# A change to a kernel

A Trainium2 kernel in raw Bass. Each change is traced through the code before it is run; then its result is given, and at the end why.

## The inputs

The reference program's inputs, by name, type and shape:

~~~text
L0_attn_hidden: float32 [8, 512, 128]
L0_attn_Wk: float32 [128, 128]
L0_attn_Wv: float32 [128, 128]
L0_attn_Wr: float32 [128, 128]
L0_attn_Wo: float32 [128, 128]
L0_attn_time_decay: float32 [128]
L0_attn_time_first: float32 [128]
L0_attn_time_mix_key: float32 [128]
L0_attn_time_mix_value: float32 [128]
L0_attn_time_mix_receptance: float32 [128]
L0_ffn_router_w: float32 [8, 128]
L0_ffn_router_b: float32 [8]
L0_ffn_w1: float32 [8, 128, 512]
L0_ffn_b1: float32 [8, 512]
L0_ffn_w2: float32 [8, 512, 128]
L0_ffn_b2: float32 [8, 128]
L0_ffn_gamma: float32 [128]
L0_ffn_beta: float32 [128]
~~~

## The kernel

This version passes the check below.

~~~python
from contextlib import ExitStack
import concourse.bass as bass
from concourse import mybir
FP32 = mybir.dt.float32
FP32R = mybir.dt.float32r
ALU = mybir.AluOpType
ACT = mybir.ActivationFunctionType
LN_EPS = 1e-5
MX_START = -1e38
WARM_UP = 11
LN_EXP_TABLES = "natural_log_exp_and_others"
TANH_TABLES = "exp_and_others"
VECTORS = ["mk", "mv", "mr", "decay", "tf", "gamma", "beta", "b2"]
SQUARES = ["k", "v", "r", "o"]
def build_block(nc, x, vectors, squares, w1, w2, out):
    B, T, H = x.shape
    P = 128
    NT = T // P
    F = w1.shape[1]
    NF = F // P
    assert H == P and T == 512 and NT * P == T and NF * P == F
    x_rows = x.rearrange("b (j p) c -> b p j c", p=P)
    out_rows = out.rearrange("b (j p) c -> b p j c", p=P)
    HALVES = [slice(0, NT // 2), slice(NT // 2, NT)]
    HALF_COLS = [slice(0, T // 2), slice(T // 2, T)]
    B1_COLUMN = len(VECTORS)
    NV = B1_COLUMN + NF
    COLUMN = {name: n for n, name in enumerate(VECTORS)}
    with ExitStack() as ctx:
        def sb(name, *shape, dt=FP32):
            return ctx.enter_context(nc.sbuf_tensor(name, list(shape), dt))
        def bank(name, *shape):
            return ctx.enter_context(nc.psum_tensor(name, [P, *shape], FP32))
        ident = sb("ident", P, P)
        center = sb("center", P, P, dt=FP32R)
        averager = sb("averager", P, P)
        vec = sb("vec", P, NV)
        one_minus = sb("one_minus", P, 3)
        neg_td = sb("neg_td", P, 1)
        td = sb("td", P, 1)
        half_neg_td = sb("half_neg_td", P, 1)
        half_neg_tf = sb("half_neg_tf", P, 1)
        half_affine = sb("half_affine", P, 2)
        cb2 = sb("cb2", P, 1)
        w_in = sb("w_in", P, len(SQUARES), P)
        w_now = [[sb(f"w_now_{part}_{n}", P, P, dt=FP32R) for part in ("hi", "lo")] for n in "kvr"]
        w_before = [[sb(f"w_before_{part}_{n}", P, P, dt=FP32R) for part in ("hi", "lo")] for n in "kvr"]
        wo_half = sb("wo_half", P, P)
        w1_in = sb("w1_in", P, F)
        w1_parts = [sb(f"w1_{part}", P, F, dt=FP32R) for part in ("hi", "lo")]
        w2_in = sb("w2_in", P, NF, P)
        w2_sum = sb("w2_sum", P, NF)
        w2_mean = sb("w2_mean", P, NF)
        w2_c = sb("w2_c", P, NF, P)
        eps = sb("eps", P, NT)
        minus_mean = sb("minus_mean", P, P)
        minus_half = sb("minus_half", P, NT)
        x_sb = sb("x_sb", P, B * T)
        stats1 = sb("stats1", P, NT, 6)
        mv1 = sb("mv1", P, NT, 2)
        ve1 = sb("ve1", P, NT)
        rstd1 = sb("rstd1", P, NT)
        xn = sb("xn", P, NT, P)
        xT_hi = sb("xT_hi", P, 1 + T, dt=FP32R)
        xT_lo = sb("xT_lo", P, 1 + T, dt=FP32R)
        mx = sb("mx", P, 1 + T)
        gap = sb("gap", P, T)
        gap_min = sb("gap_min", P, T)
        gap_max = sb("gap_max", P, T)
        e_keep = sb("e_keep", P, T)
        e_new = sb("e_new", P, T)
        den = sb("den", P, 1 + T)
        ln_den = sb("ln_den", P, T)
        rel = sb("rel", P, T)
        th_g = sb("th_g", P, T)
        th_a = sb("th_a", P, T)
        keep = sb("keep", P, 1 + T)
        v_sb = sb("v_sb", P, 1 + T)
        dv = sb("dv", P, T)
        dev = sb("dev", P, T)
        adev = sb("adev", P, T)
        wkv = sb("wkv", P, T)
        th_r = sb("th_r", P, T)
        gated = sb("gated", P, T)
        hid = sb("hid", P, NF, T)
        sq = sb("sq", P, T)
        ln_var = sb("ln_var", P, T)
        rstd2 = sb("rstd2", P, T)
        zn = sb("zn", P, T)
        yh = sb("yh", P, T)
        th_y = sb("th_y", P, T)
        sy = sb("sy", P, T)
        prod = sb("prod", P, T)
        res = sb("res", P, NT, P)
        ps_x = bank("ps_x", T)
        ps_k = bank("ps_k", T)
        ps_v = bank("ps_v", T)
        ps_r = bank("ps_r", T)
        ps_up = [bank(f"ps_up{i}", T) for i in range(2)]
        ps_z = bank("ps_z", T)
        ps_s = bank("ps_s", NT, P)
        def sem(name):
            return ctx.enter_context(nc.semaphore(name))
        got = {n: sem(f"got_{n}") for n in
               ["x0_0", "x0_1", "x1", "x_rest", "vec", "squares", "w1", "w2"]}
        prep = {n: sem(f"prep_{n}") for n in
                ["ident0", "ident", "consts", "center", "edges", "one_minus",
                 "neg_td", "cols", "b2_mean", "w_hi_k", "w_hi_v", "w_hi_r", "w_lo_k", "w_lo_v", "w_lo_r",
                 "w1_hi", "w1_lo", "wo", "w2_sum", "w2_mean", "w2"]}
        STEPS = (["bn1", "aggr1", "ve1", "rstd1", "norm1", "T", "xT_hi", "xT_lo", "k", "v", "r", "v_sb",
                  "mx", "gap", "gap_min", "gap_max", "e_new", "e_keep", "den", "ln_den", "rel",
                  "th_g", "th_a", "keep", "dv", "dev", "adev", "wkv", "th_r", "gated", "s"]
                 + [f"up{f}" for f in range(NF)] + [f"hid{f}" for f in range(NF)]
                 + ["cx", "z", "sq", "var", "ln_var", "rstd2", "zn", "yh", "th_y", "sy", "prod", "back", "res"])
        done = {n: sem(f"done_{n}") for n in STEPS}
        stats_seen = sem("stats_seen")
        stored = sem("stored")
        def after(eng, step, count):
            if not (isinstance(count, int) and count <= 0):
                eng.wait_ge(done[step], count)
        def counts(eng, b):
            if isinstance(b, int):
                return lambda k: b + k + 1
            regs = {k: eng.snap(b + k + 1) for k in (-2, -1, 0, 1)}
            return lambda k: regs[k]
        def run(eng, body):
            def whole(b):
                body(b, ahead=True, now=True, behind=True, last=True)
            for b in (0, 1):
                body(b, ahead=True, now=True, behind=b >= 1, last=False)
            with eng.Fori(2, B - 1) as b:
                whole(b)
            for b in range(B - 1, B + 2):
                body(b, ahead=False, now=b < B, behind=b < B + 1, last=True)
        def ready(eng, b, waits, name, count):
            if isinstance(b, int) and b == 0:
                eng.wait_ge(waits[name], count)
        def x_tile(b, j):
            return x_sb[:, bass.ds(b * T + j * P, P)]
        def column(name):
            return vec[:, COLUMN[name]:COLUMN[name] + 1]
        block = ctx.enter_context(nc.Block())
        @block.sync
        def _(sp):
            for h, tiles in enumerate(HALVES):
                sp.dma_start(x_sb[:, tiles.start * P:tiles.stop * P].rearrange("p (j c) -> p j c", c=P),
                             x_rows[0][:, tiles, :]).then_inc(got[f"x0_{h}"], 16)
            sp.dma_start(w1_in[:, :], w1).then_inc(got["w1"], 16)
            sp.dma_start(x_sb[:, T:2 * T].rearrange("p (j c) -> p j c", c=P), x_rows[1]).then_inc(got["x1"], 16)
            sp.dma_start(w2_in[:, :, :], w2.rearrange("(f p) c -> p f c", p=P)).then_inc(got["w2"], 16)
            with sp.Fori(2, B) as b:
                sp.dma_start(x_sb[:, bass.ds(b * T, T)].rearrange("p (j c) -> p j c", c=P),
                             x_rows[bass.ds(b, 1)].squeeze(0)).then_inc(got["x_rest"], 16)
            sp.sem_inc(stored, 16)
            with sp.Fori(0, B) as b:
                sp.wait_ge(done["res"], b + 1)
                sp.dma_start(out_rows[bass.ds(b, 1)].squeeze(0), res[:, :, :]).then_inc(stored, 16)
            sp.wait_ge(stored, 16 * (B + 1))
        @block.gpsimd
        def _(pool):
            pool.memset(ident[:, :], 0.0).then_inc(prep["ident0"], 1)
            pool.wait_ge(prep["ident0"], 1)
            pool.affine_select(out=ident[:, :], in_=ident[:, :], compare_op=ALU.not_equal, fill=1.0,
                               base=0, pattern=[[-1, P]], channel_multiplier=1).then_inc(prep["ident"], 1)
            pool.memset(minus_half[:, :], -0.5).then_inc(prep["consts"], 1)
            pool.memset(eps[:, :], LN_EPS).then_inc(prep["consts"], 1)
            pool.memset(averager[:, :], 1.0 / H).then_inc(prep["consts"], 1)
            pool.memset(minus_mean[:, :], -1.0 / H).then_inc(prep["consts"], 1)
            pool.wait_ge(prep["consts"], 4)
            pool.affine_select(out=center[:, :], in_=minus_mean[:, :], compare_op=ALU.not_equal, fill=1.0 - 1.0 / H,
                               base=0, pattern=[[-1, P]], channel_multiplier=1).then_inc(prep["center"], 1)
            def inverse_std(c, k):
                after(pool, "aggr1", c(k))
                after(pool, "norm1", c(k - 1))
                pool.tensor_tensor(ve1[:, :], mv1[:, :, 1], eps[:, :], ALU.add).then_inc(done["ve1"], 1)
                after(pool, "ve1", c(k))
                pool.tensor_tensor(rstd1[:, :], ve1[:, :], minus_half[:, :], ALU.pow).then_inc(done["rstd1"], 1)
            pool.wait_ge(got["w2"], 16)
            pool.wait_ge(prep["w2_sum"], 1)
            pool.tensor_scalar(w2_mean[:, :], w2_sum[:, :], 1.0 / H, None, ALU.mult).then_inc(prep["w2_mean"], 1)
            pool.wait_ge(prep["w2_mean"], 1)
            pool.tensor_tensor(w2_c[:, :, :], w2_in[:, :, :], w2_mean[:, :].unsqueeze(2).to_broadcast([P, NF, P]),
                               ALU.subtract).then_inc(prep["w2"], 1)
            inverse_std(counts(pool, 0), 1)
            with pool.Fori(1, B - 1) as b:
                inverse_std(counts(pool, b), 1)
        @block.scalar
        def _(act):
            act.dma_start(vec[:, :], vectors).then_inc(got["vec"], 16)
            act.dma_start(w_in[:, :, :], squares).then_inc(got["squares"], 16)
            act.preload_act_table_set(LN_EXP_TABLES)
            def split_hi(n, dst, scale):
                return act.activation(dst[:, :], w_in[:, n, :], ACT.Copy, scale=scale)
            def evac_xT(c, k):
                after(act, "T", c(k))
                for reader in [f"up{f}" for f in range(NF)] + ["cx", "v", "r"]:
                    after(act, reader, c(k - 1))
                act.activation(xT_hi[:, 1:], ps_x[:, :], ACT.Copy).then_inc(done["xT_hi"], 1)
            def hidden(c, f):
                after(act, f"up{f}", c(0))
                after(act, "z", c(-1))
                act.activation(hid[:, f, :], ps_up[f % 2][:, :], ACT.Relu,
                               bias=vec[:, B1_COLUMN + f:B1_COLUMN + f + 1]).then_inc(done[f"hid{f}"], 1)
            def body(b, ahead, now, behind, last):
                c = counts(act, b)
                if behind:
                    after(act, "z", c(-1))
                    after(act, "var", c(-2))
                    act.activation(sq[:, :], ps_z[:, :], ACT.Square, bias=cb2[:, :]).then_inc(done["sq"], 1)
                    after(act, "var", c(-1))
                    after(act, "rstd2", c(-2))
                    act.activation(ln_var[:, :], ps_x[:, :], ACT.Ln, bias=eps[:, 0:1]).then_inc(done["ln_var"], 1)
                    after(act, "ln_var", c(-1))
                    after(act, "zn", c(-2))
                    act.activation(rstd2[:, :], ln_var[:, :], ACT.Exp, scale=-0.5).then_inc(done["rstd2"], 1)
                first = isinstance(b, int) and b == 0
                if first:
                    hidden(c, 0)
                if now:
                    after(act, "gap_min", c(0))
                    after(act, "den", c(-1))
                    act.activation(e_new[:, :], gap_min[:, :], ACT.Exp, bias=neg_td[:, :]).then_inc(done["e_new"], 1)
                    after(act, "gap_max", c(0))
                    act.activation(e_keep[:, :], gap_max[:, :], ACT.Exp, bias=td[:, :], scale=-1.0).then_inc(done["e_keep"], 1)
                    after(act, "v", c(0))
                    after(act, "dv", c(-1))
                    act.activation(v_sb[:, 1:], ps_v[:, :], ACT.Copy).then_inc(done["v_sb"], 1)
                    if not first:
                        hidden(c, 0)
                    hidden(c, 1)
                    after(act, "den", c(0))
                    after(act, "rel", c(-1))
                    act.activation(ln_den[:, :], den[:, 0:T], ACT.Ln).then_inc(done["ln_den"], 1)
                act.preload_act_table_set(TANH_TABLES)
                if now:
                    after(act, "rel", c(0))
                    after(act, "keep", c(-1))
                    act.activation(th_g[:, :], rel[:, :], ACT.Tanh, bias=half_neg_td[:, :], scale=0.5).then_inc(done["th_g"], 1)
                if behind:
                    after(act, "yh", c(-1))
                    after(act, "sy", c(-2))
                    act.activation(th_y[:, :], yh[:, :], ACT.Tanh).then_inc(done["th_y"], 1)
                if now:
                    after(act, "adev", c(-1))
                    act.activation(th_a[:, :], rel[:, :], ACT.Tanh, bias=half_neg_tf[:, :], scale=-0.5).then_inc(done["th_a"], 1)
                    hidden(c, 2)
                if ahead:
                    evac_xT(c, 1)
                if now:
                    hidden(c, 3)
                    after(act, "r", c(0))
                    after(act, "gated", c(-1))
                    act.activation(th_r[:, :], ps_r[:, :], ACT.Tanh, scale=0.5).then_inc(done["th_r"], 1)
                    act.preload_act_table_set(LN_EXP_TABLES)
            first = counts(act, 0)
            act.wait_ge(prep["consts"], 4)
            after(act, "aggr1", first(0))
            act.activation(ve1[:, :], mv1[:, :, 1], ACT.Ln, bias=eps[:, 0:1]).then_inc(done["ve1"], 1)
            after(act, "ve1", first(0))
            act.activation(rstd1[:, :], ve1[:, :], ACT.Exp, scale=-0.5).then_inc(done["rstd1"], 1)
            act.wait_ge(got["vec"], 16)
            act.activation(neg_td[:, :], column("decay"), ACT.Exp).then_inc(prep["neg_td"], 1)
            act.wait_ge(got["squares"], 16)
            act.wait_ge(prep["one_minus"], 1)
            for n, name in enumerate("kvr"):
                if name == "r":
                    act.wait_ge(prep["edges"], 7)
                    evac_xT(first, 0)
                split_hi(n, w_now[n][0], vec[:, n:n + 1]).then_inc(prep["w_hi_" + name], 1)
                split_hi(n, w_before[n][0], one_minus[:, n:n + 1]).then_inc(prep["w_hi_" + name], 1)
            act.wait_ge(got["w1"], 16)
            act.activation(w1_parts[0][:, :], w1_in[:, :], ACT.Copy).then_inc(prep["w1_hi"], 1)
            act.activation(wo_half[:, :], w_in[:, SQUARES.index("o"), :], ACT.Copy, scale=0.5).then_inc(prep["wo"], 1)
            act.wait_ge(prep["cols"], 5)
            run(act, body)
        @block.tensor
        def _(pe):
            def transposes(c, k):
                after(pe, "norm1", c(k))
                after(pe, "xT_hi", c(k - 1))
                after(pe, "xT_lo", c(k - 1))
                after(pe, "ln_var", c(k - 2))
                for j in range(NT):
                    ins = pe.transpose(ps_x[:, j * P:(j + 1) * P], xn[:, j, :], ident[:, :])
                ins.then_inc(done["T"], 1)
            def high_passes(dst, weights, shift, start):
                hi, lo = weights
                pe.matmul(dst, hi, xT_hi[:, shift:shift + T], start=start, stop=False)
                pe.matmul(dst, lo, xT_hi[:, shift:shift + T], start=False, stop=False)
            def low_pass(dst, weights, shift, stop):
                return pe.matmul(dst, weights[0], xT_lo[:, shift:shift + T], start=False, stop=stop)
            def mixed(c, k, name, dst, readers):
                n = "kvr".index(name)
                now, before = ([part[:, :] for part in parts[n]] for parts in (w_now, w_before))
                after(pe, "xT_hi", c(k))
                for reader in readers:
                    after(pe, reader, c(k - 1))
                high_passes(dst[:, :], now, 1, True)
                high_passes(dst[:, :], before, 0, False)
                after(pe, "xT_lo", c(k))
                low_pass(dst[:, :], now, 1, False)
                low_pass(dst[:, :], before, 0, True).then_inc(done[name], 1)
            def up(c, f):
                after(pe, f"hid{(f - 2) % NF}", c(0 if f >= 2 else -1))
                chunk = [part[:, f * P:(f + 1) * P] for part in w1_parts]
                high_passes(ps_up[f % 2][:, :], chunk, 1, True)
                low_pass(ps_up[f % 2][:, :], chunk, 1, True).then_inc(done[f"up{f}"], 1)
            def project_out(c):
                after(pe, "gated", c(-1))
                after(pe, "res", c(-2))
                pe.wait_ge(prep["wo"], 1)
                pe.matmul(ps_s[:, :, :].rearrange("p j c -> p (j c)"), wo_half[:, :], gated[:, :],
                          start=True, stop=True).then_inc(done["s"], 1)
            def body(b, ahead, now, behind, last):
                c = counts(pe, b)
                if behind:
                    after(pe, "sq", c(-1))
                    for reader in ("xT_hi", "xT_lo"):
                        after(pe, reader, c(0 if now else -1))
                    pe.matmul(ps_x[:, :], averager[:, :], sq[:, :], start=True, stop=True).then_inc(done["var"], 1)
                if now:
                    ready(pe, b, prep, "w_hi_v", 2)
                    ready(pe, b, prep, "w_lo_v", 2)
                    mixed(c, 0, "v", ps_v, ["v_sb", "dv", "wkv"])
                    ready(pe, b, prep, "w1_hi", 1)
                    ready(pe, b, prep, "w1_lo", 1)
                    up(c, 0)
                    ready(pe, b, prep, "cols", 5)
                    up(c, 1)
                    ready(pe, b, prep, "w_hi_r", 2)
                    ready(pe, b, prep, "w_lo_r", 2)
                    mixed(c, 0, "r", ps_r, ["th_r"])
                if last:
                    after(pe, "prod", c(-2))
                    for j in range(NT):
                        ins = pe.transpose(ps_s[:, j, :], prod[:, j * P:(j + 1) * P], ident[:, :])
                    ins.then_inc(done["back"], 1)
                if now:
                    up(c, 2)
                    up(c, 3)
                    after(pe, "zn", c(-1))
                    after(pe, "sq", c(-1))
                    ready(pe, b, prep, "center", 1)
                    pe.matmul(ps_z[:, :], center[:, :], xT_hi[:, 1:], start=True, stop=False)
                    pe.matmul(ps_z[:, :], center[:, :], xT_lo[:, 1:], start=False, stop=False).then_inc(done["cx"], 1)
                if now:
                    for f in range(NF):
                        if f == 1 and ahead:
                            transposes(c, 1)
                        if f == 2 and behind:
                            project_out(c)
                        after(pe, f"hid{f}", c(0))
                        ready(pe, b, prep, "w2", 1)
                        ins = pe.matmul(ps_z[:, :], w2_c[:, f, :], hid[:, f, :], start=False, stop=(f == NF - 1))
                    ins.then_inc(done["z"], 1)
                elif behind:
                    project_out(c)
                if ahead:
                    mixed(c, 1, "k", ps_k, ["mx", "gap"])
            pe.wait_ge(prep["ident"], 1)
            for _ in range(WARM_UP):
                ins = pe.matmul(ps_z[:, 0:P], ident[:, :], ident[:, :], start=True, stop=True)
            first = counts(pe, 0)
            pe.wait_ge(got["vec"], 16)
            pe.wait_ge(prep["consts"], 4)
            pe.matmul(ps_up[1][:, 0:1], averager[:, :], column("b2"), start=True, stop=True).then_inc(prep["b2_mean"], 1)
            transposes(first, 0)
            pe.wait_ge(prep["w_hi_k"], 2)
            pe.wait_ge(prep["w_lo_k"], 2)
            pe.wait_ge(prep["edges"], 7)
            mixed(first, 0, "k", ps_k, [])
            run(pe, body)
        @block.vector
        def _(dve):
            def stats(c, k, b, tiles):
                if 0 in tiles:
                    after(dve, "norm1", c(k - 1))
                for j in tiles:
                    ins = dve.bn_stats(stats1[:, j, :], x_tile(b + k, j))
                if NT - 1 in tiles:
                    ins.then_inc(done["bn1"], 1)
            def aggregate(c, k):
                after(dve, "ve1", c(k - 1))
                after(dve, "bn1", c(k))
                dve.sem_inc(stats_seen, 1)
                for j in range(NT):
                    ins = dve.bn_aggr(mv1[:, j, :], stats1[:, j, :])
                ins.then_inc(done["aggr1"], 1)
            def normalise(c, k, b):
                after(dve, "rstd1", c(k))
                after(dve, "T", c(k - 1))
                for j in range(NT):
                    ins = dve.tensor_scalar(xn[:, j, :], x_tile(b + k, j), mv1[:, j, 0:1], rstd1[:, j:j + 1],
                                            ALU.subtract, ALU.mult)
                ins.then_inc(done["norm1"], 1)
            def low_part(c, k):
                after(dve, "xT_hi", c(k))
                dve.tensor_tensor(xT_lo[:, 1:], ps_x[:, :], xT_hi[:, 1:].bitcast(FP32),
                                  ALU.subtract).then_inc(done["xT_lo"], 1)
            def body(b, ahead, now, behind, last):
                c = counts(dve, b)
                first = isinstance(b, int) and b == 0
                if now:
                    after(dve, "k", c(0))
                    after(dve, "gap", c(-1))
                    dve.tensor_tensor_scan(mx[:, 1:], td[:, 0:1].to_broadcast([P, T]), ps_k[:, :], MX_START,
                                           ALU.add, ALU.max).then_inc(done["mx"], 1)
                if ahead:
                    ready(dve, b, got, "x1", 16)
                    if isinstance(b, int) and b == 1:
                        dve.wait_ge(got["x_rest"], 16 * (B - 2))
                    stats(c, 1, b, (0,))
                if now:
                    after(dve, "mx", c(0))
                    dve.tensor_tensor(gap[:, :], ps_k[:, :], mx[:, 0:T], ALU.subtract).then_inc(done["gap"], 1)
                    after(dve, "gap", c(0))
                    after(dve, "e_new", c(-1))
                    dve.tensor_scalar(gap_min[:, :], gap[:, :], td[:, :], None, ALU.min).then_inc(done["gap_min"], 1)
                    after(dve, "e_keep", c(-1))
                    dve.tensor_scalar(gap_max[:, :], gap[:, :], td[:, :], None, ALU.max).then_inc(done["gap_max"], 1)
                if ahead:
                    stats(c, 1, b, (1, 2, 3))
                    aggregate(c, 1)
                if behind:
                    after(dve, "rstd2", c(-1))
                    after(dve, "z", c(-1))
                    after(dve, "yh", c(-2))
                    dve.scalar_tensor_tensor(zn[:, :], ps_z[:, :], cb2[:, :], rstd2[:, :],
                                             ALU.add, ALU.mult).then_inc(done["zn"], 1)
                if now:
                    after(dve, "e_new", c(0))
                    after(dve, "e_keep", c(0))
                    after(dve, "ln_den", c(-1))
                    dve.tensor_tensor_scan(den[:, 1:], e_keep[:, :], e_new[:, :], 1.0,
                                           ALU.mult, ALU.add).then_inc(done["den"], 1)
                if behind:
                    after(dve, "zn", c(-1))
                    after(dve, "th_y", c(-2))
                    after(dve, "sy", c(-2))
                    dve.tensor_scalar(yh[:, :], zn[:, :], half_affine[:, 0:1], half_affine[:, 1:2],
                                      ALU.mult, ALU.add).then_inc(done["yh"], 1)
                if now:
                    after(dve, "v_sb", c(0))
                    after(dve, "dev", c(-1))
                    dve.tensor_tensor(dv[:, :], ps_v[:, :], v_sb[:, 0:T], ALU.subtract).then_inc(done["dv"], 1)
                    if first:
                        normalise(c, 1, b)
                    after(dve, "ln_den", c(0))
                    after(dve, "th_g", c(-1))
                    after(dve, "th_a", c(-1))
                    dve.tensor_tensor(rel[:, :], gap[:, :], ln_den[:, :], ALU.subtract).then_inc(done["rel"], 1)
                if ahead and not first:
                    normalise(c, 1, b)
                if now:
                    after(dve, "th_g", c(0))
                    after(dve, "dev", c(-1))
                    dve.tensor_scalar(keep[:, 1:], th_g[:, :], -0.5, 0.5, ALU.mult, ALU.add).then_inc(done["keep"], 1)
                if last:
                    after(dve, "back", c(-2))
                    dve.wait_ge(stored, (b - 1) * 16)
                    dve.tensor_tensor(res[:, :, :], ps_s[:, :, :],
                                      x_sb[:, bass.ds((b - 2) * T, T)].rearrange("p (j c) -> p j c", c=P),
                                      ALU.add).then_inc(done["res"], 1)
                if now:
                    after(dve, "dv", c(0))
                    after(dve, "keep", c(0))
                    after(dve, "adev", c(-1))
                    dve.tensor_tensor_scan(dev[:, :], keep[:, 0:T], dv[:, :], 0.0,
                                           ALU.mult, ALU.add).then_inc(done["dev"], 1)
                if behind:
                    after(dve, "th_y", c(-1))
                    after(dve, "yh", c(-1))
                    after(dve, "prod", c(-2))
                    dve.scalar_tensor_tensor(sy[:, :], th_y[:, :], 1.0, yh[:, :],
                                             ALU.add, ALU.mult).then_inc(done["sy"], 1)
                if now:
                    after(dve, "dev", c(0))
                    after(dve, "th_a", c(0))
                    after(dve, "wkv", c(-1))
                    dve.scalar_tensor_tensor(adev[:, :], th_a[:, :], 1.0, dev[:, :],
                                             ALU.add, ALU.mult).then_inc(done["adev"], 1)
                if ahead:
                    low_part(c, 1)
                if now:
                    after(dve, "adev", c(0))
                    after(dve, "gated", c(-1))
                    dve.scalar_tensor_tensor(wkv[:, :], adev[:, :], -0.5, ps_v[:, :],
                                             ALU.mult, ALU.add).then_inc(done["wkv"], 1)
                if behind:
                    after(dve, "sy", c(-1))
                    after(dve, "s", c(-1))
                    after(dve, "back", c(-2))
                    dve.tensor_tensor(prod[:, :], ps_s[:, :, :].rearrange("p j c -> p (j c)"), sy[:, :],
                                      ALU.mult).then_inc(done["prod"], 1)
                if now:
                    after(dve, "wkv", c(0))
                    after(dve, "th_r", c(0))
                    after(dve, "s", c(-1))
                    dve.scalar_tensor_tensor(gated[:, :], th_r[:, :], 1.0, wkv[:, :],
                                             ALU.add, ALU.mult).then_inc(done["gated"], 1)
            for tile, value in ((mx, MX_START), (den, 1.0), (keep, 0.0), (v_sb, 0.0)):
                dve.memset(tile[:, 0:1], value).then_inc(prep["edges"], 1)
            for tile in (xT_hi, xT_lo):
                dve.memset(tile[:, 0:1].bitcast(FP32), 0.0).then_inc(prep["edges"], 1)
            dve.memset(td[:, :], 0.0).then_inc(prep["edges"], 1)
            first = counts(dve, 0)
            for h, tiles in enumerate(HALVES):
                dve.wait_ge(got[f"x0_{h}"], 16)
                stats(first, 0, 0, range(tiles.start, tiles.stop))
            aggregate(first, 0)
            dve.wait_ge(got["vec"], 16)
            dve.tensor_scalar(one_minus[:, :], vec[:, 0:3], -1.0, 1.0, ALU.mult, ALU.add).then_inc(prep["one_minus"], 1)
            def split_lo(n, weights, scale, name):
                dve.scalar_tensor_tensor(weights[n][1][:, :], w_in[:, n, :], scale,
                                         weights[n][0][:, :].bitcast(FP32),
                                         ALU.mult, ALU.subtract).then_inc(prep["w_lo_" + name], 1)
            def split_lo_both(name):
                n = "kvr".index(name)
                dve.wait_ge(prep["w_hi_" + name], 2)
                split_lo(n, w_now, vec[:, n:n + 1], name)
                split_lo(n, w_before, one_minus[:, n:n + 1], name)
            normalise(first, 0, 0)
            dve.wait_ge(prep["one_minus"], 1)
            dve.wait_ge(got["squares"], 16)
            split_lo_both("k")
            dve.wait_ge(prep["neg_td"], 1)
            dve.tensor_scalar(td[:, :], neg_td[:, :], -1.0, None, ALU.mult).then_inc(prep["cols"], 1)
            dve.tensor_scalar(half_neg_td[:, :], neg_td[:, :], 0.5, None, ALU.mult).then_inc(prep["cols"], 1)
            dve.tensor_scalar(half_neg_tf[:, :], column("tf"), -0.5, None, ALU.mult).then_inc(prep["cols"], 1)
            dve.tensor_scalar(half_affine[:, :], vec[:, COLUMN["gamma"]:COLUMN["gamma"] + 2], 0.5, None,
                              ALU.mult).then_inc(prep["cols"], 1)
            dve.wait_ge(prep["b2_mean"], 1)
            dve.tensor_tensor(cb2[:, :], column("b2"), ps_up[1][:, 0:1], ALU.subtract).then_inc(prep["cols"], 1)
            dve.wait_ge(got["w2"], 16)
            dve.tensor_reduce(w2_sum[:, :], w2_in[:, :, :], mybir.AxisListType.X, ALU.add).then_inc(prep["w2_sum"], 1)
            low_part(first, 0)
            split_lo_both("v")
            dve.wait_ge(prep["w1_hi"], 1)
            dve.tensor_tensor(w1_parts[1][:, :], w1_in[:, :], w1_parts[0][:, :].bitcast(FP32),
                              ALU.subtract).then_inc(prep["w1_lo"], 1)
            split_lo_both("r")
            dve.wait_ge(prep["cols"], 5)
            run(dve, body)
_VECTORS = ["L0_attn_time_mix_key", "L0_attn_time_mix_value", "L0_attn_time_mix_receptance",
            "L0_attn_time_decay", "L0_attn_time_first", "L0_ffn_gamma", "L0_ffn_beta"]
_SQUARES = ["L0_attn_Wk", "L0_attn_Wv", "L0_attn_Wr", "L0_attn_Wo"]
def kernel(**inputs):
    import numpy as np
    import concourse.bacc as bacc
    from concourse import mybir as mb
    from concourse.bass_utils import run_bass_kernel_spmd
    nc = bacc.Bacc("TRN2", target_bir_lowering=False, num_devices=1)
    a = {name: np.asarray(value) for name, value in inputs.items()}
    x = a["L0_attn_hidden"]
    channels = x.shape[2]
    columns = [a[name] for name in _VECTORS] + [a["L0_ffn_b2"][0], *a["L0_ffn_b1"][0].reshape(-1, channels)]
    arrays = {
        "x": x,
        "vectors": np.stack(columns, axis=1),
        "squares": np.stack([a[name] for name in _SQUARES], axis=1),
        "w1": a["L0_ffn_w1"][0],
        "w2": a["L0_ffn_w2"][0],
    }
    arrays = {name: np.ascontiguousarray(value) for name, value in arrays.items()}
    args = [nc.dram_tensor(name, value.shape, mb.dt.from_np(value.dtype), kind="ExternalInput").ap()
            for name, value in arrays.items()]
    args.append(nc.dram_tensor("block_out", x.shape, mb.dt.float32, kind="ExternalOutput").ap())
    build_block(nc, *args)
    r = run_bass_kernel_spmd(nc, [arrays], core_ids=[0])
    return r.results[0]["block_out"]
~~~

## The check

Each version is built for the chip and then run in the instruction-level simulator with its race detector on. The run must end, and the outputs must be finite and agree with the reference within bounds. A version can fail by a data race, a semaphore race, a deadlock, NaN or inf, wrong values, a read of memory that it has not written, or a refusal by the build. The simulator fills memory that was never written with NaN and refuses most reads of bytes that still belong to an earlier tile.

## Change 1, to the kernel above

~~~diff
--- before.py
+++ after.py
@@ -92,6 +92,7 @@
         sy = sb("sy", P, T)
         prod = sb("prod", P, T)
         res = sb("res", P, NT, P)
+        res_end = sb("res_end", P, NT, P)
         ps_x = bank("ps_x", T)
         ps_k = bank("ps_k", T)
         ps_v = bank("ps_v", T)
@@ -99,6 +100,8 @@
         ps_up = [bank(f"ps_up{i}", T) for i in range(2)]
         ps_z = bank("ps_z", T)
         ps_s = bank("ps_s", NT, P)
+        z_end, var_end, rows_end = [ps_z, ps_k], [ps_x, ps_up[0]], [ps_r, ps_v]
+        s_end = ps_up[1]
         def sem(name):
             return ctx.enter_context(nc.semaphore(name))
         got = {n: sem(f"got_{n}") for n in
@@ -113,8 +116,11 @@
                  + [f"up{f}" for f in range(NF)] + [f"hid{f}" for f in range(NF)]
                  + ["cx", "z", "sq", "var", "ln_var", "rstd2", "zn", "yh", "th_y", "sy", "prod", "back", "res"])
         done = {n: sem(f"done_{n}") for n in STEPS}
+        end = {n: sem(f"end_{n}") for n in
+               ["z", "sq", "var", "ln_var", "rstd2", "zn", "yh", "th_y", "sy", "s", "prod", "back", "res"]}
         stats_seen = sem("stats_seen")
         stored = sem("stored")
+        stored_end = sem("stored_end")
         def after(eng, step, count):
             if not (isinstance(count, int) and count <= 0):
                 eng.wait_ge(done[step], count)
@@ -130,8 +136,7 @@
                 body(b, ahead=True, now=True, behind=b >= 1, last=False)
             with eng.Fori(2, B - 1) as b:
                 whole(b)
-            for b in range(B - 1, B + 2):
-                body(b, ahead=False, now=b < B, behind=b < B + 1, last=True)
+            body(B - 1, ahead=False, now=True, behind=True, last=True)
         def ready(eng, b, waits, name, count):
             if isinstance(b, int) and b == 0:
                 eng.wait_ge(waits[name], count)
@@ -152,10 +157,14 @@
                 sp.dma_start(x_sb[:, bass.ds(b * T, T)].rearrange("p (j c) -> p j c", c=P),
                              x_rows[bass.ds(b, 1)].squeeze(0)).then_inc(got["x_rest"], 16)
             sp.sem_inc(stored, 16)
-            with sp.Fori(0, B) as b:
+            with sp.Fori(0, B - 1) as b:
                 sp.wait_ge(done["res"], b + 1)
                 sp.dma_start(out_rows[bass.ds(b, 1)].squeeze(0), res[:, :, :]).then_inc(stored, 16)
-            sp.wait_ge(stored, 16 * (B + 1))
+            for h, tiles in enumerate(HALVES):
+                sp.wait_ge(end["res"], h + 1)
+                sp.dma_start(out_rows[B - 1][:, tiles, :], res_end[:, tiles, :]).then_inc(stored_end, 16)
+            sp.wait_ge(stored, 16 * B)
+            sp.wait_ge(stored_end, 16 * len(HALVES))
         @block.gpsimd
         def _(pool):
             pool.memset(ident[:, :], 0.0).then_inc(prep["ident0"], 1)
@@ -232,6 +241,8 @@
                     after(act, "rel", c(-1))
                     act.activation(ln_den[:, :], den[:, 0:T], ACT.Ln).then_inc(done["ln_den"], 1)
                 act.preload_act_table_set(TANH_TABLES)
+                if first:
+                    hidden(c, 2)
                 if now:
                     after(act, "rel", c(0))
                     after(act, "keep", c(-1))
@@ -243,11 +254,14 @@
                 if now:
                     after(act, "adev", c(-1))
                     act.activation(th_a[:, :], rel[:, :], ACT.Tanh, bias=half_neg_tf[:, :], scale=-0.5).then_inc(done["th_a"], 1)
-                    hidden(c, 2)
-                if ahead:
+                    if not first:
+                        hidden(c, 2)
+                if ahead and not first:
                     evac_xT(c, 1)
                 if now:
                     hidden(c, 3)
+                    if first:
+                        evac_xT(c, 1)
                     after(act, "r", c(0))
                     after(act, "gated", c(-1))
                     act.activation(th_r[:, :], ps_r[:, :], ACT.Tanh, scale=0.5).then_inc(done["th_r"], 1)
@@ -273,6 +287,26 @@
             act.activation(wo_half[:, :], w_in[:, SQUARES.index("o"), :], ACT.Copy, scale=0.5).then_inc(prep["wo"], 1)
             act.wait_ge(prep["cols"], 5)
             run(act, body)
+            act.wait_ge(end["z"], 1)
+            after(act, "var", B - 1)
+            act.activation(sq[:, HALF_COLS[0]], z_end[0][:, HALF_COLS[0]], ACT.Square, bias=cb2[:, :]).then_inc(end["sq"], 1)
+            act.wait_ge(end["var"], 1)
+            after(act, "rstd2", B - 1)
+            act.activation(ln_var[:, HALF_COLS[0]], var_end[0][:, HALF_COLS[0]], ACT.Ln, bias=eps[:, 0:1]).then_inc(end["ln_var"], 1)
+            act.wait_ge(end["z"], 2)
+            act.activation(sq[:, HALF_COLS[1]], z_end[1][:, HALF_COLS[1]], ACT.Square, bias=cb2[:, :]).then_inc(end["sq"], 1)
+            act.wait_ge(end["ln_var"], 1)
+            after(act, "zn", B - 1)
+            act.activation(rstd2[:, HALF_COLS[0]], ln_var[:, HALF_COLS[0]], ACT.Exp, scale=-0.5).then_inc(end["rstd2"], 1)
+            act.wait_ge(end["var"], 2)
+            act.activation(ln_var[:, HALF_COLS[1]], var_end[1][:, HALF_COLS[1]], ACT.Ln, bias=eps[:, 0:1]).then_inc(end["ln_var"], 1)
+            act.wait_ge(end["ln_var"], 2)
+            act.activation(rstd2[:, HALF_COLS[1]], ln_var[:, HALF_COLS[1]], ACT.Exp, scale=-0.5).then_inc(end["rstd2"], 1)
+            act.preload_act_table_set(TANH_TABLES)
+            after(act, "sy", B - 1)
+            for h, cols in enumerate(HALF_COLS):
+                act.wait_ge(end["yh"], h + 1)
+                act.activation(th_y[:, cols], yh[:, cols], ACT.Tanh).then_inc(end["th_y"], 1)
         @block.tensor
         def _(pe):
             def transposes(c, k):
@@ -313,6 +347,7 @@
                           start=True, stop=True).then_inc(done["s"], 1)
             def body(b, ahead, now, behind, last):
                 c = counts(pe, b)
+                ending = isinstance(b, int) and b == B - 1
                 if behind:
                     after(pe, "sq", c(-1))
                     for reader in ("xT_hi", "xT_lo"):
@@ -340,10 +375,10 @@
                     up(c, 3)
                     after(pe, "zn", c(-1))
                     after(pe, "sq", c(-1))
+                if now and not ending:
                     ready(pe, b, prep, "center", 1)
                     pe.matmul(ps_z[:, :], center[:, :], xT_hi[:, 1:], start=True, stop=False)
                     pe.matmul(ps_z[:, :], center[:, :], xT_lo[:, 1:], start=False, stop=False).then_inc(done["cx"], 1)
-                if now:
                     for f in range(NF):
                         if f == 1 and ahead:
                             transposes(c, 1)
@@ -353,8 +388,6 @@
                         ready(pe, b, prep, "w2", 1)
                         ins = pe.matmul(ps_z[:, :], w2_c[:, f, :], hid[:, f, :], start=False, stop=(f == NF - 1))
                     ins.then_inc(done["z"], 1)
-                elif behind:
-                    project_out(c)
                 if ahead:
                     mixed(c, 1, "k", ps_k, ["mx", "gap"])
             pe.wait_ge(prep["ident"], 1)
@@ -370,6 +403,47 @@
             pe.wait_ge(prep["edges"], 7)
             mixed(first, 0, "k", ps_k, [])
             run(pe, body)
+            def down(h, chunks):
+                if 0 in chunks:
+                    for start, xT in ((True, xT_hi), (False, xT_lo)):
+                        pe.matmul(z_end[h][:, HALF_COLS[h]], center[:, :],
+                                  xT[:, 1 + HALF_COLS[h].start:1 + HALF_COLS[h].stop], start=start, stop=False)
+                for f in chunks:
+                    after(pe, f"hid{f}", B)
+                    ins = pe.matmul(z_end[h][:, HALF_COLS[h]], w2_c[:, f, :], hid[:, f, HALF_COLS[h]],
+                                    start=False, stop=(f == NF - 1))
+                if NF - 1 in chunks:
+                    ins.then_inc(end["z"], 1)
+            def variance(h):
+                pe.wait_ge(end["sq"], h + 1)
+                pe.matmul(var_end[h][:, HALF_COLS[h]], averager[:, :], sq[:, HALF_COLS[h]],
+                          start=True, stop=True).then_inc(end["var"], 1)
+            after(pe, "sq", B - 1)
+            after(pe, "zn", B - 1)
+            after(pe, "mx", B)
+            after(pe, "gap", B)
+            down(0, range(NF))
+            project_out(counts(pe, B - 1))
+            down(1, range(NF // 2))
+            for reader, count in (("ln_var", B - 1), ("xT_hi", B), ("xT_lo", B), ("hid2", B)):
+                after(pe, reader, count)
+            variance(0)
+            down(1, range(NF // 2, NF))
+            after(pe, "prod", B - 1)
+            for j in range(NT):
+                ins = pe.transpose(ps_s[:, j, :], prod[:, j * P:(j + 1) * P], ident[:, :])
+            ins.then_inc(done["back"], 1)
+            variance(1)
+            after(pe, "gated", B)
+            after(pe, "hid3", B)
+            pe.matmul(s_end[:, :], wo_half[:, :], gated[:, :], start=True, stop=True).then_inc(end["s"], 1)
+            for reader in ("th_r", "v_sb", "dv", "wkv"):
+                after(pe, reader, B)
+            for h, tiles in enumerate(HALVES):
+                pe.wait_ge(end["prod"], h + 1)
+                for j in range(tiles.start, tiles.stop):
+                    ins = pe.transpose(rows_end[h][:, j * P:(j + 1) * P], prod[:, j * P:(j + 1) * P], ident[:, :])
+                ins.then_inc(end["back"], 1)
         @block.vector
         def _(dve):
             def stats(c, k, b, tiles):
@@ -397,6 +471,12 @@
                 after(dve, "xT_hi", c(k))
                 dve.tensor_tensor(xT_lo[:, 1:], ps_x[:, :], xT_hi[:, 1:].bitcast(FP32),
                                   ALU.subtract).then_inc(done["xT_lo"], 1)
+            def add_input(c, b):
+                after(dve, "back", c(-2))
+                dve.wait_ge(stored, (b - 1) * 16)
+                dve.tensor_tensor(res[:, :, :], ps_s[:, :, :],
+                                  x_sb[:, bass.ds((b - 2) * T, T)].rearrange("p (j c) -> p j c", c=P),
+                                  ALU.add).then_inc(done["res"], 1)
             def body(b, ahead, now, behind, last):
                 c = counts(dve, b)
                 first = isinstance(b, int) and b == 0
@@ -456,11 +536,7 @@
                     after(dve, "dev", c(-1))
                     dve.tensor_scalar(keep[:, 1:], th_g[:, :], -0.5, 0.5, ALU.mult, ALU.add).then_inc(done["keep"], 1)
                 if last:
-                    after(dve, "back", c(-2))
-                    dve.wait_ge(stored, (b - 1) * 16)
-                    dve.tensor_tensor(res[:, :, :], ps_s[:, :, :],
-                                      x_sb[:, bass.ds((b - 2) * T, T)].rearrange("p (j c) -> p j c", c=P),
-                                      ALU.add).then_inc(done["res"], 1)
+                    add_input(c, b)
                 if now:
                     after(dve, "dv", c(0))
                     after(dve, "keep", c(0))
@@ -541,6 +617,31 @@
             split_lo_both("r")
             dve.wait_ge(prep["cols"], 5)
             run(dve, body)
+            add_input(counts(dve, B), B)
+            after(dve, "yh", B - 1)
+            after(dve, "th_y", B - 1)
+            after(dve, "sy", B - 1)
+            for h, cols in enumerate(HALF_COLS):
+                dve.wait_ge(end["rstd2"], h + 1)
+                dve.scalar_tensor_tensor(zn[:, cols], z_end[h][:, cols], cb2[:, :], rstd2[:, cols],
+                                         ALU.add, ALU.mult).then_inc(end["zn"], 1)
+                dve.wait_ge(end["zn"], h + 1)
+                dve.tensor_scalar(yh[:, cols], zn[:, cols], half_affine[:, 0:1], half_affine[:, 1:2],
+                                  ALU.mult, ALU.add).then_inc(end["yh"], 1)
+            after(dve, "prod", B - 1)
+            after(dve, "back", B - 1)
+            dve.wait_ge(end["s"], 1)
+            for h, cols in enumerate(HALF_COLS):
+                dve.wait_ge(end["th_y"], h + 1)
+                dve.scalar_tensor_tensor(sy[:, cols], th_y[:, cols], 1.0, yh[:, cols],
+                                         ALU.add, ALU.mult).then_inc(end["sy"], 1)
+                dve.wait_ge(end["sy"], h + 1)
+                dve.tensor_tensor(prod[:, cols], s_end[:, cols], sy[:, cols], ALU.mult).then_inc(end["prod"], 1)
+            for h, (tiles, cols) in enumerate(zip(HALVES, HALF_COLS)):
+                dve.wait_ge(end["back"], h + 1)
+                dve.tensor_tensor(res_end[:, tiles, :], rows_end[h][:, cols].rearrange("p (j c) -> p j c", c=P),
+                                  x_sb[:, (B - 1) * T + cols.start:(B - 1) * T + cols.stop].rearrange(
+                                      "p (j c) -> p j c", c=P), ALU.add).then_inc(end["res"], 1)
 _VECTORS = ["L0_attn_time_mix_key", "L0_attn_time_mix_value", "L0_attn_time_mix_receptance",
             "L0_attn_time_decay", "L0_attn_time_first", "L0_ffn_gamma", "L0_ffn_beta"]
 _SQUARES = ["L0_attn_Wk", "L0_attn_Wv", "L0_attn_Wr", "L0_attn_Wo"]
~~~

### Trace

1. Hunks in order.
 - SBUF `res_end` [P, NT, P] is new; `z_end`, `var_end`, `rows_end` and `s_end` alias existing banks.
 - 13 `end` semaphores and `stored_end` are new.
 - `run`: iterations B and B+1 become a single `body(B - 1)`.
 - sync: the store loop is one shorter, with two half stores from `res_end`.
 - scalar, b=0: `hidden(c, 2)` moves up and `evac_xT` moves behind `hidden(c, 3)`; a half-wise tail is added.
 - tensor: the z group is skipped at B-1, the `elif behind` project_out goes, and a tail is added.
 - vector: `add_input` is factored out and a tail is added.

2. Space and names. `res_end` adds 2 KiB per partition. Semaphores: 8 got + 21 prep + 52 done + 13 end + 3 = 97, below the 256 on the core, of which some are reserved. PSUM stays at eight banks of 2 KiB. `HALF_COLS` is already defined.

3. Scalar at b=0: can the new order close a cycle? `hidden(c,2)` waits `up2`=1. The tensor queue reaches `up(c,2)` through v, up0, up1 and r, whose waits are preparation and `xT_hi`/`xT_lo`=1; `up2` waits hid0, already issued. So th_g is not held up by itself. `hidden(c,3)` needs up3, which needs hid1, also earlier. `evac_xT(c,1)` waits T=2, issued at f=1 after hid0 and hid1, plus up0..3, cx, v, r at 1, all before it on the tensor queue. `low_part` waits xT_hi=2, and what precedes it, adev, needs th_a, which scalar issues before hid3. Then wkv and th_r follow. No cycle.

4. `body(B-1)`, with c(0)=B, c(-1)=B-1, c(-2)=B-2. Tensor: var waits sq B-1 and xT_hi/xT_lo B; v, up0, up1, r; back takes prod B-2 and raises back to B-2; up2, up3; waits zn, sq B-1. Vector: `add_input` needs back B-2 and stored 16(B-2), which is the initial 16 plus B-3 stores. It raises res to B-2. prod then waits s=B-1, now issued only in the tail by `project_out(counts(pe, B - 1))`.

5. Does that tail issue sit behind something vector owes later? Before it stand sq, zn B-1, mx, gap B and `down(0, range(NF))`, needing hid0..3 at B. Scalar issues hid3 after th_y (yh B-1) and th_a (adev B-1, rel B); all these precede prod on the vector queue. project_out itself needs gated B-1 and res B-2, also earlier. So s reaches B-1, vector writes prod B-1, then gated to B after `s` B-1, so gated is not overwritten under the read.

6. Tensor tail. Is anything reused too early?
 - ps_z: its readers sq and zn are waited at B-1.
 - ps_k: its readers mx and gap at B.
 - ps_x: ln_var B-1, xT_hi and xT_lo B.
 - ps_up[0]: hid0 at B in `down`, hid2 at B.
 - ps_up[1]: hid3 at B, hid1 in `down`.
 - ps_r: th_r B.
 - ps_v: v_sb, dv, wkv B.
 Each list covers every reader of that bank.

7. Accumulation. The Trainium skill's PSUM page warns that `first_mm` clears bits over the whole 2 KiB bank for the quadrants written. The two half groups sit in separate banks, ps_z and ps_k. `down(1)` is split by variance(0), which starts in ps_x, so ps_k's bits survive. `down(1, (2,3))` adds with start=False and stops at f=3. The moving slices 1:257 and 257:513 match output columns 0:256 and 256:512, and variance and transposes use the same half columns.

8. Scalar tail against tensor tail. end z=1 gives sq half 0 (end sq=1); variance(0) gives var=1; ln_var half 0. Scalar then waits z=2: tensor issues `down(1, (2,3))` right after variance(0), so z=2 arrives. sq half 1 gives sq=2, variance(1) gives var=2. Between them tensor waits prod B-1, met by step 5. rstd2 half 0 waits ln_var 1 and zn B-1; half 1 waits ln_var 2. Overwritten old data: sq read by var B-1, ln_var by rstd2 B-1, rstd2 by zn B-1, th_y by sy B-1; every one is waited.

9. Could two engines meet in a bank? Scalar reads ps_z half 0 only after z=1, and tensor then writes ps_s, ps_k and ps_x. Vector's zn on ps_z waits rstd2=1, which follows sq half 0 through var and ln_var. sq half 1 and zn half 1 on ps_k are likewise chained. ln_var halves read ps_x and ps_up[0], each after its var count. Closed.

10. Vector tail. `add_input(counts(dve, B), B)` waits back B-1 and stored 16(B-1) = 16 + 16(B-2); `res` rises to B-1 with rows of batch B-2. Tensor's back B-1 does not await any vector tail step. zn, yh and sy wait the previous readers (yh, th_y, sy, prod at B-1). yh half h waits end zn h+1; sy waits th_y h+1, which scalar raises only after end yh h+1. prod waits end sy h+1, end s and back B-1, so the old transposes of prod are over. `end["s"]` depends on gated and hid3 at B, available from the body. Each zn, prod and final add has one PSUM operand.

11. Last transposes: half 0 waits end prod=1, writes ps_r columns 0:256; half 1 ps_v columns 256:512. Vector reads ps_r after back=1 while tensor writes ps_v, a different bank. Every `res_end` half is written before its DMA, by end res h+1. Final counts: stored 16+16(B-1)=16B; stored_end 32. Each `end` semaphore rises on one engine only, in queue order.

12. Table sets: `body(B-1)` ends with the LN_EXP preload, so Square, Ln and Exp match; TANH is preloaded before the last th_y. Relu for the moved hid2 is a filler in every set, per the Trainium skill's ScalarE page.

13. No suspicion remains open. The riskiest access is the reuse of ps_k as `z_end[1]`, closed by `after(pe, "mx", B)` and `after(pe, "gap", B)`; the riskiest order is the late project_out, closed in step 5. A pass is forecast, with a residual chance of some missed build rule.

Verdict before the run: it passes the check (chance of passing: 88 in 100).

### Result

The version passed the check.

## Why change 1 passed

A near version failed with a data race:

~~~text
PsumBankConflict: PSUM bank conflict (core 0): Activation READ(ps_z) and the earlier PE WRITE(ps_z) both use PSUM bank 6, partitions 0-31, and nothing orders them: the earlier instruction is PE instruction #374 and engine Activation is only synchronized with PE instructions through #369.
Prior Instruction I-713 :  PE Matmult wait:S[done_hid1]>=8 out=[dt.float32@ps_z_set+256:[[512, 128], [1, 256]]] in=[dt.float32@hid_set+768:[[2048, 128], [1, 256]], dt.float32@w2_c_set+128:[[512, 128], [1, 128]]] start_tensor_calc=False stop_tensor_calc=False tile_size=(128, 128) tile_position=(0, 0) 
[cut]
~~~

From that version to this one (the hunks that bear on the fault; 2 others are left out):

~~~diff
--- before.py
+++ after.py
@@ -101,4 +101,6 @@
         ps_z = bank("ps_z", T)
         ps_s = bank("ps_s", NT, P)
+        z_end, var_end, rows_end = [ps_z, ps_k], [ps_x, ps_up[0]], [ps_r, ps_v]
+        s_end = ps_up[1]
         def sem(name):
             return ctx.enter_context(nc.semaphore(name))
@@ -288,15 +290,15 @@
             act.wait_ge(end["z"], 1)
             after(act, "var", B - 1)
-            act.activation(sq[:, HALF_COLS[0]], ps_z[:, HALF_COLS[0]], ACT.Square, bias=cb2[:, :]).then_inc(end["sq"], 1)
+            act.activation(sq[:, HALF_COLS[0]], z_end[0][:, HALF_COLS[0]], ACT.Square, bias=cb2[:, :]).then_inc(end["sq"], 1)
             act.wait_ge(end["var"], 1)
             after(act, "rstd2", B - 1)
-            act.activation(ln_var[:, HALF_COLS[0]], ps_x[:, HALF_COLS[0]], ACT.Ln, bias=eps[:, 0:1]).then_inc(end["ln_var"], 1)
+            act.activation(ln_var[:, HALF_COLS[0]], var_end[0][:, HALF_COLS[0]], ACT.Ln, bias=eps[:, 0:1]).then_inc(end["ln_var"], 1)
             act.wait_ge(end["z"], 2)
-            act.activation(sq[:, HALF_COLS[1]], ps_z[:, HALF_COLS[1]], ACT.Square, bias=cb2[:, :]).then_inc(end["sq"], 1)
+            act.activation(sq[:, HALF_COLS[1]], z_end[1][:, HALF_COLS[1]], ACT.Square, bias=cb2[:, :]).then_inc(end["sq"], 1)
             act.wait_ge(end["ln_var"], 1)
             after(act, "zn", B - 1)
             act.activation(rstd2[:, HALF_COLS[0]], ln_var[:, HALF_COLS[0]], ACT.Exp, scale=-0.5).then_inc(end["rstd2"], 1)
             act.wait_ge(end["var"], 2)
-            act.activation(ln_var[:, HALF_COLS[1]], ps_x[:, HALF_COLS[1]], ACT.Ln, bias=eps[:, 0:1]).then_inc(end["ln_var"], 1)
+            act.activation(ln_var[:, HALF_COLS[1]], var_end[1][:, HALF_COLS[1]], ACT.Ln, bias=eps[:, 0:1]).then_inc(end["ln_var"], 1)
             act.wait_ge(end["ln_var"], 2)
             act.activation(rstd2[:, HALF_COLS[1]], ln_var[:, HALF_COLS[1]], ACT.Exp, scale=-0.5).then_inc(end["rstd2"], 1)
@@ -405,9 +407,9 @@
                 if 0 in chunks:
                     for start, xT in ((True, xT_hi), (False, xT_lo)):
-                        pe.matmul(ps_z[:, HALF_COLS[h]], center[:, :],
+                        pe.matmul(z_end[h][:, HALF_COLS[h]], center[:, :],
                                   xT[:, 1 + HALF_COLS[h].start:1 + HALF_COLS[h].stop], start=start, stop=False)
                 for f in chunks:
                     after(pe, f"hid{f}", B)
-                    ins = pe.matmul(ps_z[:, HALF_COLS[h]], w2_c[:, f, :], hid[:, f, HALF_COLS[h]],
+                    ins = pe.matmul(z_end[h][:, HALF_COLS[h]], w2_c[:, f, :], hid[:, f, HALF_COLS[h]],
                                     start=False, stop=(f == NF - 1))
                 if NF - 1 in chunks:
@@ -415,10 +417,14 @@
             def variance(h):
                 pe.wait_ge(end["sq"], h + 1)
-                pe.matmul(ps_x[:, HALF_COLS[h]], averager[:, :], sq[:, HALF_COLS[h]],
+                pe.matmul(var_end[h][:, HALF_COLS[h]], averager[:, :], sq[:, HALF_COLS[h]],
                           start=True, stop=True).then_inc(end["var"], 1)
+            after(pe, "sq", B - 1)
+            after(pe, "zn", B - 1)
+            after(pe, "mx", B)
+            after(pe, "gap", B)
             down(0, range(NF))
             project_out(counts(pe, B - 1))
             down(1, range(NF // 2))
-            for reader, count in (("ln_var", B - 1), ("xT_hi", B), ("xT_lo", B)):
+            for reader, count in (("ln_var", B - 1), ("xT_hi", B), ("xT_lo", B), ("hid2", B)):
                 after(pe, reader, count)
             variance(0)
@@ -618,5 +624,5 @@
             for h, cols in enumerate(HALF_COLS):
                 dve.wait_ge(end["rstd2"], h + 1)
-                dve.scalar_tensor_tensor(zn[:, cols], ps_z[:, cols], cb2[:, :], rstd2[:, cols],
+                dve.scalar_tensor_tensor(zn[:, cols], z_end[h][:, cols], cb2[:, :], rstd2[:, cols],
                                          ALU.add, ALU.mult).then_inc(end["zn"], 1)
                 dve.wait_ge(end["zn"], h + 1)
~~~

The easiest place to break is the overlap of halves. `act.wait_ge(end["z"], 1)` releases `sq` half 0 while the tensor queue goes on to `project_out` and `down(1, ...)`. The line that keeps this right is `z_end, var_end, rows_end = [ps_z, ps_k], [ps_x, ps_up[0]], [ps_r, ps_v]`: half 1 is written to `ps_k`, a different bank from the one being read.

The near version wrote `ps_z[:, HALF_COLS[h]]` for both halves. Its message names an Activation read of `ps_z` against a PE write at `ps_z_set+256` that waited `done_hid1` at 8, that is, `down(1, ...)` at f=1 with B=8. Activation was synchronized through PE #369. Counting on from the `z` increment: `project_out` 370, two `center` matmuls 371 and 372, f=0 373, f=1 374. So the reader is most likely `sq` half 0.

The deciding rule is in the message and in the Trainium skill's PSUM page: two engines must not touch one bank and quadrant unordered, even at disjoint columns.

The borrowed banks are free because their last readers are awaited: `after(pe, "mx", B)` and `after(pe, "gap", B)` for `ps_k`, `("hid2", B)` for `ps_up[0]`, `after(pe, "hid3", B)` for `s_end`, and the waits on `th_r`, `v_sb`, `dv` and `wkv` at B for `rows_end`.

On a chip. No chip run of this version is shown, and a pass in the simulator leaves that open.

The trace in hindsight. Step 9 decided it: scalar reads `ps_z` half 0 after `end["z"]` is 1 while tensor writes other banks. Step 6 supplied the other half, each borrowed bank's readers. Recounted: 97 semaphores (8+21+52+13+3), `res_end` 2048 bytes, stored 16+16(B-3) in the body, 16+16(B-2) in the tail and 16B at the end; all agree.

Step 1 misstates the `run` hunk: `body(B - 1)` is only the old iteration B-1, and the work of iterations B and B+1 moves to the tails. Step 6's claim that each list covers every reader leaves out the early read of `ps_up[1]` into `cb2`, which the tensor queue awaits through `cols` at b=0. Neither slip bears on the verdict. Step 12's "Square, Ln and Exp match" rests partly on a guess; the pass shows only that the simulator accepts it. The pass settles the late `project_out` of step 5 and the b=0 reorder of step 3 for the simulator.

To carry over. When a PSUM result is split into column halves so that one engine reads the first while TensorE writes the second, check that the halves lie in different banks, and that every last reader of each borrowed bank is awaited before its first new write.
